# A change to a kernel

A Trainium2 kernel in raw Bass. Each change is traced through the code before it is run; then its result is given, and at the end why.

## The inputs

From the reference program:

~~~python
kernel_name = 'mk_conv_preact_d2_conv_nchw1024_r2_9e8e17'
~~~

The reference program's inputs, by name, type and shape:

~~~text
x: float32 [16, 512, 32, 32]
L0_conv_W: float32 [8, 64, 576]
L0_conv_b: float32 [8, 64]
L1_conv_conv1_w: float32 [128, 512]
L1_conv_conv1_b: float32 [128]
L1_conv_bn1_g: float32 [128]
L1_conv_bn1_b: float32 [128]
L1_conv_bn1_m: float32 [128]
L1_conv_bn1_v: float32 [128]
L1_conv_off_w: float32 [18, 128, 3, 3]
L1_conv_off_b: float32 [18]
L1_conv_dconv_w: float32 [128, 128, 3, 3]
L1_conv_dconv_b: float32 [128]
L1_conv_bn2_g: float32 [128]
L1_conv_bn2_b: float32 [128]
L1_conv_bn2_m: float32 [128]
L1_conv_bn2_v: float32 [128]
L1_conv_conv2_w: float32 [512, 128]
L1_conv_conv2_b: float32 [512]
L1_conv_bn3_g: float32 [512]
L1_conv_bn3_b: float32 [512]
L1_conv_bn3_m: float32 [512]
L1_conv_bn3_v: float32 [512]
~~~

## The kernel

This version passes the check below. Parts that the changes do not touch are left out, as marked.

~~~python
import concourse.bass as bass
from concourse import mybir
from contextlib import ExitStack
def build_program(nc, x, w_group, b_group, w_in, w_off, b_off, w_def, w_out, bn, eye, fold, blocks, offset_fold,
                  grid, tables, out):
    f32, f16, i32, u32 = mybir.dt.float32, mybir.dt.float16, mybir.dt.int32, mybir.dt.uint32
    ALU = mybir.AluOpType
    ACT = mybir.ActivationFunctionType
    IMAGES, CHANNELS, HEIGHT, WIDTH = 16, 512, 32, 32
    PIX = HEIGHT * WIDTH
    HALF = PIX // 2
    HROWS = HEIGHT // 2
    QUADS = CHANNELS // 128
    GROUPS = 8
    GIN = CHANNELS // GROUPS
    TAPS = 9
    PITCH = WIDTH + 2
    PLANE = PITCH * (HEIGHT + 2)
    TILES = 9
    ROWS = TILES * 128
    HPLANE = PITCH * (HEIGHT + 3)
    NDX = ROWS + PITCH
    CH = 128
    OFFS = 2 * TAPS
    CHUNKS = 2 * TAPS
    SHIFT = 2
    RING = 3
    TBUFS = 3
    PER = 4
    ROW = 4 * CH
    COLS = PIX // GIN
    EPS = 1e-5
    ctx = ExitStack()
    with ctx:
        def sb(name, shape, dt):
            return ctx.enter_context(nc.sbuf_tensor("sb_" + name, shape, dt))
        def sem(name):
            return ctx.enter_context(nc.semaphore(name))
# ... lines 39 to 67 left out
        bn_s = sb("bn_s", [128, 6], f32)
        bn_t = sb("bn_t", [128, 6], f32)
# ... lines 70 to 74 left out
        gs2 = sb("gs2", [128, QUADS, 6], f32)
        h_bias = sb("h_bias", [128, 1], f32)
# ... lines 77 to 86 left out
        banks = [ctx.enter_context(nc.psum_tensor(f"bank{n}", [128, 512], f32)) for n in range(8)]
# ... lines 88 to 92 left out
        shift_ps = small_ps[:, 32:33]
# ... lines 94 to 110 left out
        var1_done = sem("var1_done")
        root1_done = sem("root1_done")
        scale1_done = sem("scale1_done")
        norm1_done = sem("norm1_done")
        low1_done = sem("low1_done")
        stats2_done = sem("stats2_done")
        agg2_chain = sem("agg2_chain")
        mean2_done = sem("mean2_done")
        read2_done = sem("read2_done")
        chain2 = sem("chain2")
        var2_done = sem("var2_done")
        root2_done = sem("root2_done")
        scale2_done = sem("scale2_done")
        w1_done = sem("w1_done")
        shift_done = sem("shift_done")
        bias_done = sem("bias_done")
        conv_done = sem("conv_done")
        conv_out = sem("conv_out")
        shuf_done = sem("shuf_done")
# ... lines 130 to 138 left out
        off_done = sem("off_done")
        off_out = sem("off_out")
        offT_done = sem("offT_done")
# ... lines 142 to 155 left out
        N_CONSTS = 14
        def count(per, image, n):
            total = image * per + n
            return max(total, 0) if isinstance(image, int) else total
        def run(eng, step):
            for t in (-2, -1, 0, 1):
                step(t, t % 2, t >= 1, t >= 0, t >= -1, True)
            with eng.Fori(1, IMAGES // 2 - 1) as j:
                for u in (0, 1):
                    step(2 * j + u, u, True, True, True, True)
            step(IMAGES - 2, 0, True, True, True, False)
            step(IMAGES - 1, 1, True, True, False, False)
            step(IMAGES, 0, True, False, False, False)
        UNITS = [
            [("c", 0, 0), ("c", 0, 1)], [("c", 1, 0), ("c", 1, 1)], [("s", 0, 0), ("c", 2, 0)],
            [("s", 0, 1), ("c", 2, 1)], [("c", 3, 0), ("c", 3, 1)], [("s", 1, 0), ("c", 4, 0)],
            [("s", 1, 1), ("c", 4, 1)], [("c", 5, 0), ("c", 5, 1)], [("s", 2, 0), ("c", 6, 0)],
            [("s", 2, 1), ("c", 6, 1)], [("c", 7, 0), ("c", 7, 1)], [("s", 3, 0)], [("s", 3, 1)],
        ] + [[]] * 5
        IN_CONV = {11: (0, 1), 12: (2,), 13: (3,)}
        TABLE_SLOTS = {14: range(0, 2), 15: range(2, 5), 16: range(5, 8), 17: range(8, 9)}
        SUM_SLOTS = (2, 3, 4, 5)
        APPLY_SLOTS = (8, 9, 10, 12)
        def plane(ap, row, col, nrows):
            v = ap[:, row * PITCH:(row + nrows) * PITCH]
            return v.rearrange("p (r c) -> p r c", c=PITCH)[:, :, col:col + WIDTH]
        block = ctx.enter_context(nc.Block())
        @block.sync
        def _(sp):
            sp.wait_ge(zeroed, 1)
            for dst, src in ((raw_wg[0:64, :], w_group), (raw_wg[64:128, :], w_group), (bias0[0:64, :], b_group),
                             (w1[:, :], w_in), (raw_wo, w_off), (bias_off[0:OFFS, :], b_off), (wd[:, :], w_def),
                             (w2[:, :], w_out), (bn_sb[:, :, :], bn), (eye_sb[:, :], eye), (fold_sb[:, :], fold),
                             (blocks_sb[:, :], blocks), (ofold_sb[:, :], offset_fold), (grid_sb[:, :], grid)):
                sp.dma_start(dst, src).then_inc(consts_in, 16)
            def step(t, u, tail, b, a2, a1):
                last, nxt, new = t - 1, t + 1, t + 2
                def store(image, half, q):
                    sp.wait_ge(sum_done, count(2 * QUADS, image, half * QUADS + q + 1))
                    dst = out[bass.ds(image, 1), q].rearrange("a p n -> (a p) n")
                    sp.dma_start(dst[:, half * HALF:(half + 1) * HALF], res[:, q, :]).then_inc(stored[q], 16)
                if a1:
                    sp.wait_ge(mid_done, count(2 * QUADS, t, 2 * QUADS))
                    for q in range(QUADS):
                        sp.dma_start(x_in[:, u, q, :], x[bass.ds(new, 1), q].rearrange("a p n -> (a p) n"))\
                          .then_inc(x_loaded[u][q], 16)
                for q in range(QUADS if tail else 0):
                    store(last, 1, q)
                for s in range(CHUNKS):
                    for m in TABLE_SLOTS.get(s, ()) if a2 else ():
                        sp.wait_ge(tile_out, count(TILES, nxt, m + 1))
                        sp.dma_start(tables[(u + 1) % 2][m * 128:(m + 1) * 128, :], table_sb[:, m % TBUFS, :])\
                          .then_inc(tile_stored[m % TBUFS], 16)
                    if b and 0 <= s - SHIFT - 2 - TAPS + 1 < QUADS:
                        store(t, 0, s - SHIFT - 2 - TAPS + 1)
            run(sp, step)
            for q in range(QUADS):
                sp.wait_ge(stored[q], 16 * IMAGES * 2)
        @block.gpsimd
        def _(pool):
            def step(t, u, tail, b, a2, a1):
                if not b:
                    return
                pool.wait_ge(pos_done, count(1, t, 1))
                for n in range(TBUFS):
                    pool.wait_ge(tile_stored[n], count(16 * TILES // TBUFS, t, 16 * TILES // TBUFS))
                for c in range(CHUNKS):
                    half, k = divmod(c, TAPS)
                    pool.wait_ge(val_done, count(CHUNKS, t, c - RING + 1))
                    pool.sem_inc(pool_passed, 1)
                    for i in range(PER):
                        pool.indirect_dma_start(
                            out=rows[:, (c % RING) * PER + i, :], out_offset=None, in_=tables[u],
                            in_offset=bass.IndirectOffsetOnAxis(
                                ap=ridx[:, u, half * PER + i, k:k + 1].bitcast(u32), axis=0),
                        ).then_inc(gathered[c % RING], 16)
            run(pool, step)
        @block.scalar
        def _(act):
# ... lines 235 to 244 left out
            def step(t, u, tail, b, a2, a1):
                last, nxt, new = t - 1, t + 1, t + 2
                pn = (u + 1) % 2
                def chunk_at(s, lag):
                    v = s - SHIFT - lag
                    if v >= 0:
                        return (t, v) if b else (None, None)
                    return (last, v + CHUNKS) if tail and v + CHUNKS >= 0 else (None, None)
                def value_out(image, c):
                    act.wait_ge(valT_done, count(CHUNKS, image, c + 1))
                    act.wait_ge(def_done, count(CHUNKS, image, c - 1))
                    nc.scalar.activation(valT[:, c % 2, :], valT_ps[c % 2][:, :], ACT.Copy).then_inc(val_out, 1)
                def deform_out(image, half):
                    act.wait_ge(def_done, count(CHUNKS, image, TAPS * (half + 1)))
                    act.wait_ge(out_done, count(2 * QUADS, image, half * QUADS))
                    nc.scalar.activation(mid[:, :], def_ps[:, :], ACT.Identity, bias=bn_t[:, 1:2],
                                         scale=bn_s[:, 1:2]).then_inc(d_out, 1)
                def relu_out(image, half, q):
                    act.wait_ge(out_done, count(2 * QUADS, image, half * QUADS + q + 1))
                    act.wait_ge(stored[q], count(32, image, 16 * half))
                    nc.scalar.activation(res[:, q, :], out_ps[:, :], ACT.Relu, bias=bn_t[:, 2 + q:3 + q],
                                         scale=bn_s[:, 2 + q:3 + q]).then_inc(relu_done, 1)
                def conv_to_sbuf(g, half):
                    act.wait_ge(conv_done, count(2 * GROUPS, nxt, 2 * g + half + 1))
                    act.wait_ge(shuf_done, count(2 * QUADS, nxt, 2 * ((g - 3) // 2) + 2 if g >= 3 else 0))
                    if g == 2:
                        act.wait_ge(offT_done, count(1, nxt, 0))
                    nc.scalar.activation(conv_sb[:, g % 3, half * HALF:(half + 1) * HALF], pair_ps[half][:, :],
                                         ACT.Identity, bias=bias0[:, g:g + 1]).then_inc(conv_out, 1)
                def sums1_of(q):
                    act.wait_ge(x_loaded[u][q], (new - u) * 8 + 16)
                    if q == 0:
                        act.wait_ge(low1_done, count(2 * QUADS, new, 0))
                        act.wait_ge(mean1_done, count(1, new, 0))
                    for n, func in enumerate((ACT.Identity, ACT.Square)):
                        act.wait_ge(sums_done, count(2 * QUADS, new, 2 * q + n))
                        nc.scalar.activation(norm1[:, :], x_in[:, u, q, :], func,
                                             accum_out=sums1[:, n, q:q + 1]).then_inc(sums_done, 1)
                def apply1(q):
                    act.wait_ge(scale1_done, count(1, new, 1))
                    act.wait_ge(low1_done, count(2 * QUADS, new, 2 * q))
                    nc.scalar.activation(norm1[:, :], x_in[:, u, q, :], ACT.Identity, bias=gs1[:, 4, q:q + 1],
                                         scale=gs1[:, 3, q:q + 1]).then_inc(norm1_done, 1)
                    act.wait_ge(conv_done, count(2 * GROUPS, nxt, 4 * q + 4))
                    for e in (0, 1):
                        p = slice(64 * e, 64 * e + 64)
                        nc.scalar.activation(
                            plane(split1[p, 2 * q + e, :], 1, 1, HEIGHT),
                            x_in[p, u, q, :].rearrange("p (r c) -> p r c", c=WIDTH), ACT.Identity,
                            bias=gs1[p, 4, q:q + 1], scale=gs1[p, 3, q:q + 1]).then_inc(norm1_done, 1)
                def root2(q):
                    act.wait_ge(var2_done, count(QUADS, nxt, q + 1))
                    nc.scalar.activation(gs2[:, q, 2:3], gs2[:, q, 1:2], ACT.Sqrt, bias=eps_sb[:, 0:1])\
                      .then_inc(root2_done, 1)
                def scale_w1(q):
                    act.wait_ge(scale2_done, count(QUADS, nxt, q + 1))
                    act.wait_ge(in_done, count(2, nxt, 0))
                    w = slice(q * CH, (q + 1) * CH)
                    nc.scalar.activation(w1_norm[:, w], w1[:, w], ACT.Identity, scale=gs2[:, q, 3:4])\
                      .then_inc(w1_done, 1)
                def h_out():
                    act.wait_ge(bias_done, count(1, nxt, 1))
                    act.wait_ge(tile_done, count(TILES, nxt, 0))
                    act.wait_ge(h_low, count(1, nxt, 0))
                    act.wait_ge(diff_done, count(3, nxt, 0))
                    for half in (0, 1):
                        act.wait_ge(in_done, count(2, nxt, half + 1))
                        nc.scalar.activation(
                            plane(h_sb[:, :], 1 + half * HROWS, 1, HROWS),
                            pair_ps[half][:, :].rearrange("p (r c) -> p r c", c=WIDTH), ACT.Relu,
                            bias=h_bias[:, 0:1], scale=bn_s[:, 0:1]).then_inc(h_done, 1)
                    act.wait_ge(h_done, count(2, nxt, 2))
                    act.wait_ge(off_done, count(2, nxt, 0))
                    nc.scalar.activation(h_split[:, 0, :], h_sb[:, :], ACT.Copy).then_inc(h_high, 1)
                def tile_to_sbuf(m):
                    act.wait_ge(tile_done, count(TILES, nxt, m + 1))
                    act.wait_ge(tile_stored[m % TBUFS], count(16 * TILES // TBUFS, nxt, 16 * (m // TBUFS)))
                    nc.scalar.activation(table_sb[:, m % TBUFS, :], shuf_ps[:, :], ACT.Copy).then_inc(tile_out, 1)
                def offsets_out(half):
                    act.wait_ge(off_done, count(2, nxt, half + 1))
                    act.wait_ge(offT_done, count(1, nxt, 0))
                    nc.scalar.activation(offs_sb[:, half * HALF:(half + 1) * HALF], pair_ps[half][0:2 * OFFS, :],
                                         ACT.Identity, bias=bias_off[0:2 * OFFS, 0:1]).then_inc(off_out, 1)
                for s in range(CHUNKS):
                    image, c = chunk_at(s, 2)
                    if image is not None and c % TAPS == TAPS - 1:
                        deform_out(image, c // TAPS)
                    convs = [unit for unit in UNITS[s] if unit[0] == "c"] if a2 else []
                    if convs:
                        conv_to_sbuf(*convs[0][1:])
                    if a2 and s in (5, 8, 11, 13):
                        root2((5, 8, 11, 13).index(s))
                    if a2 and s in (6, 9, 12, 14):
                        if s < 13:
                            scale_w1((6, 9, 12).index(s))
                    if a1 and s == 7:
                        act.wait_ge(var1_done, count(1, new, 1))
                        nc.scalar.activation(gs1[:, 2, :], gs1[:, 1, :], ACT.Sqrt, bias=eps_sb[:, 0:1])\
                          .then_inc(root1_done, 1)
                    image, c = chunk_at(s, 0)
                    if image is not None:
                        value_out(image, c)
                    if a2 and s == 13:
                        scale_w1(3)
                    if a2 and s == 14:
                        h_out()
                    for m in TABLE_SLOTS.get(s, ()) if a2 else ():
                        tile_to_sbuf(m)
                        if m == 4:
                            offsets_out(0)
                    if a1 and s in SUM_SLOTS:
                        sums1_of(SUM_SLOTS.index(s))
                    if a1 and s in APPLY_SLOTS:
                        apply1(APPLY_SLOTS.index(s))
                    for unit in convs[1:]:
                        conv_to_sbuf(*unit[1:])
                    for q in range(QUADS):
                        image, c = chunk_at(s, 2 + q)
                        if image is not None and c % TAPS == TAPS - 1:
                            relu_out(image, c // TAPS, q)
                    if a2 and s == CHUNKS - 1:
                        offsets_out(1)
            run(act, step)
        @block.vector
        def _(dve):
            nc.vector.memset(bias0[:, :], 0.0)
            nc.vector.memset(bias_off[:, :], 0.0).then_inc(zeroed, 1)
            nc.vector.memset(split1[:, :, :].rearrange("p a b -> p (a b)").bitcast(f32), 0.0)
            nc.vector.memset(h_sb[:, :], 0.0)
            nc.vector.memset(eps_sb[:, :], EPS).then_inc(zeroed, 1)
            dve.wait_ge(bn_sqrt, 1)
            nc.vector.reciprocal(bn_t[:, :], bn_tmp[:, :]).then_inc(bn_chain, 1)
            dve.wait_ge(bn_chain, 1)
            nc.vector.tensor_tensor(bn_s[:, :], bn_t[:, :], bn_sb[:, :, 0], ALU.mult)
            nc.vector.tensor_tensor(bn_tmp[:, :], bn_sb[:, :, 4], bn_sb[:, :, 2], ALU.subtract).then_inc(bn_chain, 1)
            dve.wait_ge(bn_chain, 2)
            nc.vector.tensor_tensor(bn_t[:, :], bn_tmp[:, :], bn_s[:, :], ALU.mult).then_inc(bn_chain, 1)
            dve.wait_ge(bn_chain, 3)
            nc.vector.tensor_tensor(bn_t[:, :], bn_t[:, :], bn_sb[:, :, 1], ALU.add).then_inc(bn_chain, 1)
            dve.wait_ge(w_high, 1)
            for g in range(GROUPS):
# ... lines 386 to 389 left out
            def step(t, u, tail, b, a2, a1):
                last, nxt, new = t - 1, t + 1, t + 2
                pn = (u + 1) % 2
                def chunk_at(s, lag):
                    v = s - SHIFT - lag
                    if v >= 0:
                        return (t, u, v) if b else (None, None, None)
                    return (last, pn, v + CHUNKS) if tail and v + CHUNKS >= 0 else (None, None, None)
                def interpolate(image, parity, c):
                    half, k = divmod(c, TAPS)
                    first = (c % RING) * PER
                    dve.wait_ge(gathered[c % RING],
                                count(16 * PER * CHUNKS // RING, image, 16 * PER * (c // RING + 1)))
                    for i in range(PER):
                        r = rows[:, first + i, :]
                        op = nc.vector.scalar_tensor_tensor(
                            r[:, 0:2 * CH], r[:, 2 * CH:4 * CH], frac[:, parity, half * PER + i, k, 0:1],
                            r[:, 0:2 * CH], ALU.mult, ALU.add)
                    op.then_inc(lerp_y, 1)
                    dve.wait_ge(valT_done, count(CHUNKS, image, c - 1))
                    dve.wait_ge(lerp_y, count(CHUNKS, image, c + 1))
                    for i in range(PER):
                        r = rows[:, first + i, :]
                        op = nc.vector.scalar_tensor_tensor(
                            val[:, c % 2, i * CH:(i + 1) * CH], r[:, CH:2 * CH],
                            frac[:, parity, half * PER + i, k, 1:2], r[:, 0:CH], ALU.mult, ALU.add)
                    op.then_inc(val_done, 1)
                def add_residual(image, parity, half, q):
                    dve.wait_ge(relu_done, count(2 * QUADS, image, half * QUADS + q + 1))
                    nc.vector.tensor_tensor(res[:, q, :], res[:, q, :],
                                            x_mid[:, parity, q, half * HALF:(half + 1) * HALF], ALU.add)\
                      .then_inc(sum_done, 1)
                def variance1():
                    dve.wait_ge(mean1_done, count(1, new, 1))
                    nc.vector.tensor_scalar(gs1[:, 0:2, :].rearrange("p a b -> p (a b)"), stat1_ps, 1.0 / PIX, None,
                                            ALU.mult).then_inc(read1_done, 1)
                    dve.wait_ge(read1_done, count(1, new, 1))
                    nc.vector.tensor_tensor(gs1[:, 5, :], gs1[:, 0, :], gs1[:, 0, :], ALU.mult).then_inc(chain1, 1)
                    dve.wait_ge(chain1, count(2, new, 1))
                    nc.vector.tensor_tensor(gs1[:, 1, :], gs1[:, 1, :], gs1[:, 5, :], ALU.subtract)\
                      .then_inc(var1_done, 1)
                def scale1():
                    dve.wait_ge(root1_done, count(1, new, 1))
                    nc.vector.reciprocal(gs1[:, 3, :], gs1[:, 2, :]).then_inc(chain1, 1)
                    dve.wait_ge(chain1, count(2, new, 2))
                    nc.vector.scalar_tensor_tensor(gs1[:, 4, :], gs1[:, 0, :], -1.0, gs1[:, 3, :], ALU.mult,
                                                   ALU.mult).then_inc(scale1_done, 1)
                def low1(q):
                    for e in (0, 1):
                        p, o = slice(64 * e, 64 * e + 64), slice(64 - 64 * e, 128 - 64 * e)
                        dve.wait_ge(norm1_done, count(3 * QUADS, new, 3 * q + e + 2))
                        nc.vector.tensor_tensor(
                            plane(split1[o, 2 * q + e, :], 1, 1, HEIGHT),
                            norm1[p, :].rearrange("p (r c) -> p r c", c=WIDTH),
                            plane(split1[p, 2 * q + e, :], 1, 1, HEIGHT), ALU.subtract).then_inc(low1_done, 1)
                def add_shuffled(q, half):
                    dve.wait_ge(shuf_done, count(2 * QUADS, nxt, 2 * q + half + 1))
                    dve.wait_ge(sum_done, count(2 * QUADS, last, half * QUADS + q + 1))
                    h = slice(half * HALF, (half + 1) * HALF)
                    nc.vector.tensor_tensor(x_mid[:, pn, q, h], shuf_ps[:, :], x_in[:, pn, q, h], ALU.add)\
                      .then_inc(mid_done, 1)
                def statistics2(q):
                    dve.wait_ge(mid_done, count(2 * QUADS, nxt, 2 * q + 2))
                    for a in (0, 1):
                        op = nc.vector.bn_stats(raw2[:, a, :], x_mid[:, pn, q, a * HALF:(a + 1) * HALF])
                    op.then_inc(agg2_chain, 1)
                    dve.wait_ge(agg2_chain, count(2 * QUADS, nxt, 2 * q + 1))
                    dve.sem_inc(dve_passed, 1)
                    nc.vector.bn_aggr(mv2[:, q, :], raw2[:, :, :]).then_inc(agg2_chain, 1)
                    dve.wait_ge(agg2_chain, count(2 * QUADS, nxt, 2 * q + 2))
                    nc.vector.scalar_tensor_tensor(mv2[:, q, 1:2], mv2[:, q, 0:1], mv2[:, q, 0:1], mv2[:, q, 1:2],
                                                   ALU.mult, ALU.add).then_inc(stats2_done, 1)
                def variance2(q):
                    dve.wait_ge(mean2_done, count(QUADS, nxt, q + 1))
                    nc.vector.tensor_copy(gs2[:, q, 0:2], stat2_ps[:, 2 * q:2 * q + 2]).then_inc(read2_done, 1)
                    dve.wait_ge(read2_done, count(QUADS, nxt, q + 1))
                    nc.vector.tensor_tensor(gs2[:, q, 5:6], gs2[:, q, 0:1], gs2[:, q, 0:1], ALU.mult)\
                      .then_inc(chain2, 1)
                    dve.wait_ge(chain2, count(2 * QUADS, nxt, 2 * q + 1))
                    nc.vector.tensor_tensor(gs2[:, q, 1:2], gs2[:, q, 1:2], gs2[:, q, 5:6], ALU.subtract)\
                      .then_inc(var2_done, 1)
                def scale2(q):
                    dve.wait_ge(root2_done, count(QUADS, nxt, q + 1))
                    nc.vector.reciprocal(gs2[:, q, 3:4], gs2[:, q, 2:3]).then_inc(chain2, 1)
                    dve.wait_ge(chain2, count(2 * QUADS, nxt, 2 * q + 2))
                    nc.vector.scalar_tensor_tensor(gs2[:, q, 4:5], gs2[:, q, 0:1], -1.0, gs2[:, q, 3:4], ALU.mult,
                                                   ALU.mult).then_inc(scale2_done, 1)
                def differences():
                    dve.wait_ge(h_high, count(1, nxt, 1))
                    nc.vector.tensor_tensor(h_split[:, 1, :], h_sb[:, :], h_split[:, 0, :], ALU.subtract)\
                      .then_inc(h_low, 1)
                    dve.wait_ge(tile_done, count(TILES, nxt, 0))
                    nc.vector.tensor_tensor(dx, h_sb[:, 1:NDX + 1], h_sb[:, 0:NDX], ALU.subtract)\
                      .then_inc(diff_done, 1)
                    nc.vector.tensor_tensor(dy, h_sb[:, PITCH:PITCH + ROWS], h_sb[:, 0:ROWS], ALU.subtract)\
                      .then_inc(diff_done, 1)
                    dve.wait_ge(diff_done, count(3, nxt, 1))
                    nc.vector.tensor_tensor(dxy, dx[:, PITCH:PITCH + ROWS], dx[:, 0:ROWS], ALU.subtract)\
                      .then_inc(diff_done, 1)
                def coordinates():
                    dve.wait_ge(offT_done, count(1, t, 1))
                    nc.vector.tensor_tensor(pos[:, :], offT_ps[:, :], grid_sb[:, :], ALU.add).then_inc(pos_chain, 1)
                    dve.wait_ge(pos_chain, count(8, t, 1))
                    nc.vector.tensor_scalar(pos[:, :], pos[:, :], -1.0, float(HEIGHT), ALU.max, ALU.min)\
                      .then_inc(pos_chain, 1)
                    dve.wait_ge(pos_chain, count(8, t, 2))
                    nc.vector.tensor_copy(posi[:, :], pos[:, :]).then_inc(pos_chain, 1)
                    dve.wait_ge(pos_chain, count(8, t, 3))
                    nc.vector.tensor_copy(posf[:, :], posi[:, :]).then_inc(pos_chain, 1)
                    dve.wait_ge(pos_chain, count(8, t, 4))
                    nc.vector.tensor_tensor(posg[:, :], posf[:, :], pos[:, :], ALU.is_gt).then_inc(pos_chain, 1)
                    dve.wait_ge(pos_chain, count(8, t, 5))
                    nc.vector.tensor_tensor(posf[:, :], posf[:, :], posg[:, :], ALU.subtract).then_inc(pos_chain, 1)
                    dve.wait_ge(pos_chain, count(8, t, 6))
                    nc.vector.tensor_scalar(posf[:, :], posf[:, :], float(HEIGHT - 1), None, ALU.min)\
                      .then_inc(pos_chain, 1)
                    dve.wait_ge(pos_chain, count(8, t, 7))
                    yx = posf[:, :].rearrange("p (a b c) -> p a b c", b=TAPS, c=2)
                    row = posg[:, 0:8 * TAPS].rearrange("p (a b) -> p a b", b=TAPS)
                    nc.vector.scalar_tensor_tensor(row, yx[:, :, :, 0], float(PITCH), yx[:, :, :, 1], ALU.mult,
                                                   ALU.add).then_inc(pos_chain, 1)
                    dve.wait_ge(pos_chain, count(8, t, 8))
                    nc.vector.tensor_scalar(ridx[:, u, :, :], row, float(PITCH + 1), None, ALU.add)
                    nc.vector.tensor_tensor(frac[:, u, :, :, :].rearrange("p a b c -> p (a b c)"), pos[:, :],
                                            posf[:, :], ALU.subtract).then_inc(pos_done, 1)
                for s in range(CHUNKS):
                    image, parity, c = chunk_at(s, 0)
                    if image is not None:
                        interpolate(image, parity, c)
                    if b and s == 0:
                        coordinates()
                    if a2 and s == 14:
                        differences()
                    if a2 and s in (5, 8, 11):
                        variance2((5, 8, 11).index(s))
                    if a2 and s in (6, 9, 12, 13):
                        scale2((6, 9, 12, 13).index(s))
                    if a2 and s == 13:
                        dve.wait_ge(shift_done, count(1, nxt, 1))
                        nc.vector.tensor_scalar(h_bias[:, :], shift_ps, bn_s[:, 0:1], bn_t[:, 0:1], ALU.mult, ALU.add)\
                          .then_inc(bias_done, 1)
                    if a1 and s == 7:
                        variance1()
                    if a1 and s == 8:
                        scale1()
                    if a1 and s - 1 in APPLY_SLOTS:
                        low1(APPLY_SLOTS.index(s - 1))
                    for q in range(QUADS):
                        image, parity, c = chunk_at(s, 2 + q)
                        if image is not None and c % TAPS == TAPS - 1:
                            add_residual(image, parity, c // TAPS, q)
                    for unit in UNITS[s] if a2 else []:
                        if unit[0] == "s":
                            add_shuffled(*unit[1:])
                            if unit[2] == 1:
                                statistics2(unit[1])
                    if a2 and s == 12:
                        variance2(3)
            run(dve, step)
        @block.tensor
        def _(pe):
            pe.wait_ge(w_low, 1)
            def step(t, u, tail, b, a2, a1):
                last, nxt, new = t - 1, t + 1, t + 2
                pn = (u + 1) % 2
                def chunk_at(s, lag):
                    v = s - SHIFT - lag
                    if v >= 0:
                        return (t, v) if b else (None, None)
                    return (last, v + CHUNKS) if tail and v + CHUNKS >= 0 else (None, None)
                def transpose_values(image, c):
                    pe.wait_ge(val_done, count(CHUNKS, image, c + 1))
                    pe.wait_ge(val_out, count(CHUNKS, image, c - 1))
                    for i in range(PER):
                        op = nc.tensor.transpose(valT_ps[c % 2][:, i * CH:(i + 1) * CH],
                                                 val[:, c % 2, i * CH:(i + 1) * CH], eye_sb[:, :])
                    op.then_inc(valT_done, 1)
                def deform(image, c):
                    half, k = divmod(c, TAPS)
                    pe.wait_ge(val_out, count(CHUNKS, image, c + 1))
                    if k == 0:
                        pe.wait_ge(d_out, count(2, image, half))
                    nc.tensor.matmul(def_ps[:, :], wd[:, k * CH:(k + 1) * CH], valT[:, c % 2, :], start=k == 0,
                                     stop=k == TAPS - 1).then_inc(def_done, 1)
                def out_conv(image, half, q):
                    if q == 0:
                        pe.wait_ge(d_out, count(2, image, half + 1))
                    pe.wait_ge(relu_done, count(2 * QUADS, image, half * QUADS + q))
                    nc.tensor.matmul(out_ps[:, :], w2[:, q * 128:(q + 1) * 128], mid[:, :], start=True, stop=True)\
                      .then_inc(out_done, 1)
                def mean1():
                    pe.wait_ge(sums_done, count(2 * QUADS, new, 2 * QUADS))
                    if a2:
                        pe.wait_ge(read2_done, count(QUADS, nxt, 1))
                    nc.tensor.matmul(stat1_ps, blocks_sb[:, :], sums1[:, :, :].rearrange("p a b -> p (a b)"),
                                     start=True, stop=True).then_inc(mean1_done, 1)
                def mean2(q):
                    pe.wait_ge(stats2_done, count(QUADS, nxt, q + 1))
                    if q == 0:
                        pe.wait_ge(pos_done, count(1, nxt, 0))
                    elif q == 1 and a1:
                        pe.wait_ge(read1_done, count(1, new, 1))
                    else:
                        pe.wait_ge(read2_done, count(QUADS, nxt, q))
                    nc.tensor.matmul(stat2_ps[:, 2 * q:2 * q + 2], blocks_sb[:, :], mv2[:, q, :], start=True,
                                     stop=True).then_inc(mean2_done, 1)
                def group_conv(g, half):
                    pe.wait_ge(low1_done, count(2 * QUADS, nxt, g + 1))
                    n = 2 * g + half
                    if n >= 2:
                        pe.wait_ge(conv_out, count(2 * GROUPS, nxt, n - 1))
                    else:
                        pe.wait_ge(off_out, count(2, nxt, 0))
                    for k in range(TAPS):
                        ky, kx = divmod(k, 3)
                        op = nc.tensor.matmul(pair_ps[half][:, :], wg[:, g, k, :],
                                              plane(split1[:, g, :], ky + half * HROWS, kx, HROWS),
                                              start=k == 0, stop=k == TAPS - 1)
                    op.then_inc(conv_done, 1)
                def shuffle(q, half):
                    pe.wait_ge(conv_out, count(2 * GROUPS, nxt, 4 * q + 4))
                    if q == half == 0:
                        pe.wait_ge(tile_out, count(TILES, nxt, 0))
                    else:
                        pe.wait_ge(mid_done, count(2 * QUADS, nxt, 2 * q + half))
                    for e in (0, 1):
                        for jj in range(COLS // 2):
# ... lines 617 to 621 left out
                    op.then_inc(shuf_done, 1)
                def in_conv(q):
                    pe.wait_ge(w1_done, count(QUADS, nxt, q + 1))
                    for half in (0, 1):
                        if q == 0:
                            pe.wait_ge(conv_out, count(2 * GROUPS, nxt, 2 * GROUPS - 1 + half))
                        op = nc.tensor.matmul(pair_ps[half][:, :], w1_norm[:, q * CH:(q + 1) * CH],
                                              x_mid[:, pn, q, half * HALF:(half + 1) * HALF], start=q == 0,
                                              stop=q == QUADS - 1)
                        if q == QUADS - 1:
                            op.then_inc(in_done, 1)
                def shift_product():
                    pe.wait_ge(scale2_done, count(QUADS, nxt, QUADS))
                    for q in range(QUADS):
                        op = nc.tensor.matmul(shift_ps, w1[:, q * CH:(q + 1) * CH], gs2[:, q, 4:5], start=q == 0,
                                              stop=q == QUADS - 1)
                    op.then_inc(shift_done, 1)
                def table_tile(m):
                    pe.wait_ge(tile_out, count(TILES, nxt, m))
                    if m == 0:
                        pe.wait_ge(mid_done, count(2 * QUADS, nxt, 2 * QUADS))
                        pe.wait_ge(diff_done, count(3, nxt, 3))
                    r = slice(m * 128, (m + 1) * 128)
                    for i, src in enumerate((h_sb[:, r], dx[:, r], dy[:, r], dxy[:, r])):
                        op = nc.tensor.transpose(shuf_ps[:, i * CH:(i + 1) * CH], src, eye_sb[:, :])
                    op.then_inc(tile_done, 1)
                def offset_conv(m):
                    for n in range(4 * m, 4 * m + 4):
                        half, r = divmod(n, 2 * TAPS)
                        k, part = divmod(r, 2)
                        ky, kx = divmod(k, 3)
                        if n == 0:
                            pe.wait_ge(h_high, count(1, nxt, 1))
                            pe.wait_ge(h_low, count(1, nxt, 1))
                        op = nc.tensor.matmul(pair_ps[half][0:2 * OFFS, :], wo[:, k, :],
                                              plane(h_split[:, part, :], ky + half * HROWS, kx, HROWS),
                                              start=r == 0, stop=r == 2 * TAPS - 1)
                        if r == 2 * TAPS - 1:
                            op.then_inc(off_done, 1)
                def transpose_offsets():
                    pe.wait_ge(off_out, count(2, t, 2))
                    for i in range(8):
                        op = nc.tensor.matmul(offT_ps[:, i * OFFS:(i + 1) * OFFS], offs_sb[:, i * 128:(i + 1) * 128],
                                              ofold_sb[:, :], start=True, stop=True)
                    op.then_inc(offT_done, 1)
                for s in range(CHUNKS):
                    if b and s == 0:
                        transpose_offsets()
                    units = UNITS[s] if a2 else []
                    for unit in units[:1]:
                        (group_conv if unit[0] == "c" else shuffle)(*unit[1:])
                    if a2 and s == 13:
                        shift_product()
                    early = 1 if s > 14 else 0
                    if a2 and s in TABLE_SLOTS and early:
                        m = TABLE_SLOTS[s][0]
                        offset_conv(m)
                        table_tile(m)
                    image, c = chunk_at(s, 0)
                    if image is not None:
                        transpose_values(image, c)
                    if a2 and s in (4, 7, 10):
                        mean2(s // 3 - 1)
                    if a1 and s == 6:
                        mean1()
                    for q in range(QUADS):
                        image, c = chunk_at(s, 2 + q)
                        if image is not None and c % TAPS == TAPS - 1:
                            out_conv(image, c // TAPS, q)
                    for unit in units[1:]:
                        (group_conv if unit[0] == "c" else shuffle)(*unit[1:])
                    if a2:
                        for q in IN_CONV.get(s, ()):
                            in_conv(q)
                    if a2 and s == 12:
                        mean2(3)
                    if a2 and s in TABLE_SLOTS:
                        for m in TABLE_SLOTS[s][early:]:
                            offset_conv(m)
                            table_tile(m)
                    image, c = chunk_at(s, 1)
                    if image is not None:
                        deform(image, c)
            run(pe, step)
def constants():
    import numpy as np
    eye = np.eye(128, dtype=np.float32)
    fold = np.concatenate([np.eye(64, dtype=np.float32)] * 2)
    blocks = np.kron(np.eye(8, dtype=np.float32), np.full((16, 16), 1 / 16, np.float32))
# ... lines 711 to 718 left out
def kernel(x, L0_conv_W, L0_conv_b, L1_conv_conv1_w, L1_conv_conv1_b, L1_conv_bn1_g, L1_conv_bn1_b, L1_conv_bn1_m,
# ... lines 720 to 725 left out
    def wide(*vectors):
        return np.stack([np.asarray(v).reshape(-1, 128).T for v in vectors], axis=-1)
# ... lines 728 to 745 left out
    args = [nc.dram_tensor(name, a.shape, mybir.dt.from_np(a.dtype), kind="ExternalInput").ap()
            for name, a in arrays.items()]
    tables = [nc.dram_tensor(f"table{n}", (9 * 128, 512), mybir.dt.float32, kind="Internal").ap() for n in (0, 1)]
    out = nc.dram_tensor("out", (16, 4, 128, 1024), mybir.dt.float32, kind="ExternalOutput").ap()
# ... lines 750 to 753 left out
~~~

## The check

Each version is built for the chip and then run in the instruction-level simulator with its race detector on. The run must end, and the outputs must be finite and agree with the reference within bounds. A version can fail by a data race, a semaphore race, a deadlock, NaN or inf, wrong values, a read of memory that it has not written, or a refusal by the build. The simulator fills memory that was never written with NaN and refuses most reads of bytes that still belong to an earlier tile.

## Change 1, to the kernel above

~~~diff
--- before.py
+++ after.py
@@ -167,13 +167,15 @@
             step(IMAGES - 1, 1, True, True, False, False)
             step(IMAGES, 0, True, False, False, False)
         UNITS = [
-            [("c", 0, 0), ("c", 0, 1)], [("c", 1, 0), ("c", 1, 1)], [("s", 0, 0), ("c", 2, 0)],
-            [("s", 0, 1), ("c", 2, 1)], [("c", 3, 0), ("c", 3, 1)], [("s", 1, 0), ("c", 4, 0)],
-            [("s", 1, 1), ("c", 4, 1)], [("c", 5, 0), ("c", 5, 1)], [("s", 2, 0), ("c", 6, 0)],
-            [("s", 2, 1), ("c", 6, 1)], [("c", 7, 0), ("c", 7, 1)], [("s", 3, 0)], [("s", 3, 1)],
+            [("c", 0, 0), ("c", 0, 1)], [("c", 1, 0), ("c", 1, 1)], [("c", 2, 0), ("s", 0, 0)],
+            [("c", 2, 1), ("c", 3, 0)], [("s", 0, 1), ("c", 3, 1)], [("c", 4, 0), ("s", 1, 0)],
+            [("c", 4, 1), ("s", 1, 1)], [("c", 5, 0), ("c", 5, 1)], [("c", 6, 0), ("s", 2, 0)],
+            [("c", 6, 1), ("s", 2, 1)], [("c", 7, 0), ("c", 7, 1)], [("s", 3, 0)], [("s", 3, 1)],
         ] + [[]] * 5
-        IN_CONV = {11: (0, 1), 12: (2,), 13: (3,)}
-        TABLE_SLOTS = {14: range(0, 2), 15: range(2, 5), 16: range(5, 8), 17: range(8, 9)}
+        MEAN2, VAR2, ROOT2, SCALE2, W1 = (5, 7, 10, 12), (6, 8, 11, 12), (7, 9, 11, 13), (8, 10, 12, 13), (9, 11, 12, 13)
+        IN_CONV = {11: (0,), 12: (1,), 13: (2, 3)}
+        DIFF_SLOT = 14
+        TABLE_SLOTS = {15: range(0, 3), 16: range(3, 6), 17: range(6, 9)}
         SUM_SLOTS = (2, 3, 4, 5)
         APPLY_SLOTS = (8, 9, 10, 12)
         def plane(ap, row, col, nrows):
@@ -206,8 +208,8 @@
                         sp.wait_ge(tile_out, count(TILES, nxt, m + 1))
                         sp.dma_start(tables[(u + 1) % 2][m * 128:(m + 1) * 128, :], table_sb[:, m % TBUFS, :])\
                           .then_inc(tile_stored[m % TBUFS], 16)
-                    if b and 0 <= s - SHIFT - 2 - TAPS + 1 < QUADS:
-                        store(t, 0, s - SHIFT - 2 - TAPS + 1)
+                    if b and 0 <= s - SHIFT - 3 - TAPS + 1 < QUADS:
+                        store(t, 0, s - SHIFT - 3 - TAPS + 1)
             run(sp, step)
             for q in range(QUADS):
                 sp.wait_ge(stored[q], 16 * IMAGES * 2)
@@ -320,23 +322,27 @@
                     act.wait_ge(tile_done, count(TILES, nxt, m + 1))
                     act.wait_ge(tile_stored[m % TBUFS], count(16 * TILES // TBUFS, nxt, 16 * (m // TBUFS)))
                     nc.scalar.activation(table_sb[:, m % TBUFS, :], shuf_ps[:, :], ACT.Copy).then_inc(tile_out, 1)
-                def offsets_out(half):
-                    act.wait_ge(off_done, count(2, nxt, half + 1))
-                    act.wait_ge(offT_done, count(1, nxt, 0))
+                def offsets_out(image, half):
+                    act.wait_ge(off_done, count(2, image, half + 1))
+                    act.wait_ge(offT_done, count(1, image, 0))
                     nc.scalar.activation(offs_sb[:, half * HALF:(half + 1) * HALF], pair_ps[half][0:2 * OFFS, :],
                                          ACT.Identity, bias=bias_off[0:2 * OFFS, 0:1]).then_inc(off_out, 1)
                 for s in range(CHUNKS):
                     image, c = chunk_at(s, 2)
                     if image is not None and c % TAPS == TAPS - 1:
                         deform_out(image, c // TAPS)
-                    convs = [unit for unit in UNITS[s] if unit[0] == "c"] if a2 else []
-                    if convs:
-                        conv_to_sbuf(*convs[0][1:])
-                    if a2 and s in (5, 8, 11, 13):
-                        root2((5, 8, 11, 13).index(s))
-                    if a2 and s in (6, 9, 12, 14):
-                        if s < 13:
-                            scale_w1((6, 9, 12).index(s))
+                    late = [unit for unit in UNITS[s - 1][1:] if unit[0] == "c"] if a2 and s else []
+                    for unit in late:
+                        conv_to_sbuf(*unit[1:])
+                    for unit in UNITS[s][:1] if a2 else []:
+                        if unit[0] == "c":
+                            conv_to_sbuf(*unit[1:])
+                    if b and s == 0:
+                        offsets_out(t, 1)
+                    if a2 and s in ROOT2:
+                        root2(ROOT2.index(s))
+                    if a2 and s in W1:
+                        scale_w1(W1.index(s))
                     if a1 and s == 7:
                         act.wait_ge(var1_done, count(1, new, 1))
                         nc.scalar.activation(gs1[:, 2, :], gs1[:, 1, :], ACT.Sqrt, bias=eps_sb[:, 0:1])\
@@ -344,26 +350,20 @@
                     image, c = chunk_at(s, 0)
                     if image is not None:
                         value_out(image, c)
-                    if a2 and s == 13:
-                        scale_w1(3)
-                    if a2 and s == 14:
+                    if a2 and s == DIFF_SLOT:
                         h_out()
                     for m in TABLE_SLOTS.get(s, ()) if a2 else ():
                         tile_to_sbuf(m)
-                        if m == 4:
-                            offsets_out(0)
+                        if m == 5:
+                            offsets_out(nxt, 0)
                     if a1 and s in SUM_SLOTS:
                         sums1_of(SUM_SLOTS.index(s))
                     if a1 and s in APPLY_SLOTS:
                         apply1(APPLY_SLOTS.index(s))
-                    for unit in convs[1:]:
-                        conv_to_sbuf(*unit[1:])
                     for q in range(QUADS):
                         image, c = chunk_at(s, 2 + q)
                         if image is not None and c % TAPS == TAPS - 1:
                             relu_out(image, c // TAPS, q)
-                    if a2 and s == CHUNKS - 1:
-                        offsets_out(1)
             run(act, step)
         @block.vector
         def _(dve):
@@ -516,18 +516,10 @@
                     image, parity, c = chunk_at(s, 0)
                     if image is not None:
                         interpolate(image, parity, c)
-                    if b and s == 0:
-                        coordinates()
-                    if a2 and s == 14:
-                        differences()
-                    if a2 and s in (5, 8, 11):
-                        variance2((5, 8, 11).index(s))
-                    if a2 and s in (6, 9, 12, 13):
-                        scale2((6, 9, 12, 13).index(s))
-                    if a2 and s == 13:
-                        dve.wait_ge(shift_done, count(1, nxt, 1))
-                        nc.vector.tensor_scalar(h_bias[:, :], shift_ps, bn_s[:, 0:1], bn_t[:, 0:1], ALU.mult, ALU.add)\
-                          .then_inc(bias_done, 1)
+                    if a2 and s in VAR2[:3]:
+                        variance2(VAR2.index(s))
+                    if a2 and s in SCALE2:
+                        scale2(SCALE2.index(s))
                     if a1 and s == 7:
                         variance1()
                     if a1 and s == 8:
@@ -535,7 +527,7 @@
                     if a1 and s - 1 in APPLY_SLOTS:
                         low1(APPLY_SLOTS.index(s - 1))
                     for q in range(QUADS):
-                        image, parity, c = chunk_at(s, 2 + q)
+                        image, parity, c = chunk_at(s, 3 + q)
                         if image is not None and c % TAPS == TAPS - 1:
                             add_residual(image, parity, c // TAPS, q)
                     for unit in UNITS[s] if a2 else []:
@@ -543,8 +535,16 @@
                             add_shuffled(*unit[1:])
                             if unit[2] == 1:
                                 statistics2(unit[1])
-                    if a2 and s == 12:
+                    if b and s == 0:
+                        coordinates()
+                    if a2 and s == VAR2[3]:
                         variance2(3)
+                    if a2 and s == SCALE2[3]:
+                        dve.wait_ge(shift_done, count(1, nxt, 1))
+                        nc.vector.tensor_scalar(h_bias[:, :], shift_ps, bn_s[:, 0:1], bn_t[:, 0:1], ALU.mult, ALU.add)\
+                          .then_inc(bias_done, 1)
+                    if a2 and s == DIFF_SLOT:
+                        differences()
             run(dve, step)
         @block.tensor
         def _(pe):
@@ -599,7 +599,7 @@
                     if n >= 2:
                         pe.wait_ge(conv_out, count(2 * GROUPS, nxt, n - 1))
                     else:
-                        pe.wait_ge(off_out, count(2, nxt, 0))
+                        pe.wait_ge(off_out, count(2, nxt, half - 1))
                     for k in range(TAPS):
                         ky, kx = divmod(k, 3)
                         op = nc.tensor.matmul(pair_ps[half][:, :], wg[:, g, k, :],
@@ -665,23 +665,21 @@
                                               ofold_sb[:, :], start=True, stop=True)
                     op.then_inc(offT_done, 1)
                 for s in range(CHUNKS):
-                    if b and s == 0:
-                        transpose_offsets()
                     units = UNITS[s] if a2 else []
                     for unit in units[:1]:
                         (group_conv if unit[0] == "c" else shuffle)(*unit[1:])
+                    if b and s == 0:
+                        transpose_offsets()
                     if a2 and s == 13:
                         shift_product()
-                    early = 1 if s > 14 else 0
-                    if a2 and s in TABLE_SLOTS and early:
-                        m = TABLE_SLOTS[s][0]
-                        offset_conv(m)
-                        table_tile(m)
+                    if a2 and s in TABLE_SLOTS:
+                        offset_conv(TABLE_SLOTS[s][0])
+                        table_tile(TABLE_SLOTS[s][0])
                     image, c = chunk_at(s, 0)
                     if image is not None:
                         transpose_values(image, c)
-                    if a2 and s in (4, 7, 10):
-                        mean2(s // 3 - 1)
+                    if a2 and s in MEAN2[:3]:
+                        mean2(MEAN2.index(s))
                     if a1 and s == 6:
                         mean1()
                     for q in range(QUADS):
@@ -690,15 +688,13 @@
                             out_conv(image, c // TAPS, q)
                     for unit in units[1:]:
                         (group_conv if unit[0] == "c" else shuffle)(*unit[1:])
-                    if a2:
-                        for q in IN_CONV.get(s, ()):
-                            in_conv(q)
-                    if a2 and s == 12:
+                    for q in IN_CONV.get(s, ()) if a2 else ():
+                        in_conv(q)
+                    if a2 and s == MEAN2[3]:
                         mean2(3)
-                    if a2 and s in TABLE_SLOTS:
-                        for m in TABLE_SLOTS[s][early:]:
-                            offset_conv(m)
-                            table_tile(m)
+                    for m in TABLE_SLOTS.get(s, ())[1:] if a2 else ():
+                        offset_conv(m)
+                        table_tile(m)
                     image, c = chunk_at(s, 1)
                     if image is not None:
                         deform(image, c)
~~~

### Trace

**Step 1. The hunks in order.**
- `UNITS` is reordered. Some slots are now (conv, shuffle) or (conv, conv). This touches `pair_ps`, `conv_sb`, `shuf_ps`, `conv_done`, `conv_out` and `shuf_done`.
- New tuples: `MEAN2` (5,7,10,12), `VAR2` (6,8,11,12), `ROOT2` (7,9,11,13), `SCALE2` (8,10,12,13), `W1` (9,11,12,13). `IN_CONV` and `TABLE_SLOTS` move, and `DIFF_SLOT` is 14.
- SP: half-0 stores move one slot later (`sum_done`, `stored`).
- ACT: `offsets_out` takes an image. Half 1 moves to slot 0 of the next step and half 0 follows tile 5. Second-unit convs are evacuated one slot late, and root and scale_w1 slots come from the tuples.
- DVE: the order of variance2, scale2, coordinates, h_bias and differences changes, and add_residual has lag 3+q.
- PE: the `off_out` wait becomes `half - 1`, transpose_offsets comes after the first unit, and the table, mean2 and in_conv placement changes.

**Step 2. Do the convs still alternate safely on `pair_ps`?**
PE order is c00, c01, c10, c11, c20, s00, c21, c30, s01, c31, c40, s10, c41, s11, c50, c51, c60, s20, c61, s21, c70, c71, s30, s31. ACT evacuates c00 in slot 0, c01 and c10 in slot 1, c11 and c20 in 2, c21 in 3, c30 in 4, c31 and c40 in 5, c41 in 6, c50 in 7, c51 and c60 in 8, c61 in 9, c70 in 10, and c71 in 11. This is the same sequence.
For c30, n=6 waits for `conv_out` 5, which is c20 in ACT slot 2. For c70, n=14 waits for 13, which is c60. `conv_out, count(2 * GROUPS, nxt, n - 1)` closes this.

**Step 3. Can a late evacuation and a shuffle wait for each other?**
c30 waits for `shuf_done` 2 (s00 and s01). s01 is PE's first unit of slot 4 and needs `conv_out` 4 and `mid_done` 1, both met by slot 2. c50 in ACT slot 7 needs `shuf_done` 4, which s11 gives in PE slot 6. c70 in slot 10 needs 6, which s21 gives in slot 9. s30 in slot 11 needs `conv_out` 16, and c71 is evacuated at the top of ACT slot 11. No cycle appears.

**Step 4. Is `pair_ps[1]` overwritten before half 1 of the offsets is read?**
Two `off_out` increments belong to each image. c00 waits for 2·nxt−1, which image t's half 0 gives in slot 16 of the previous step. c01 waits for 2·nxt, which `offsets_out(t, 1)` gives in slot 0. PE's transpose_offsets needs `count(2, t, 2)`, the same value. ACT gets there after evacuating c00, which PE has already issued. For nxt=0 both waits clamp to 0.
How `offs_sb` is allocated is left out. The `g == 2` wait on `offT_done` remains, and nothing is concluded about aliases.

**Step 5. Residuals and stores with one more slot of lag.**
Half 0 lands in DVE slots 13 to 16, and half 1 in slots 4 to 7 of the next step. `add_shuffled(0, 1)` in slot 4 waits for the previous image's `sum_done` 5. The add_residual loop stands above the units in that slot, so the increment is already issued. `add_shuffled(1, 1)` in slot 6 needs the residual of slot 5. SP stores in slots 13 to 16, matching DVE.

**Step 6. The small PSUM regions.**
mean2(0) is in PE slot 5 and variance2(0) in DVE slot 6. mean1 in PE slot 6 waits for `read2_done` 1, and variance1 is in DVE slot 7. mean2(1) in PE slot 7 waits for `read1_done`. Each write follows the read before it through a semaphore, so no bank conflict shows here.

**Step 7. Do the counts inside variance2 and scale2 survive the new slots?**
Both functions increment `chain2`, and each waits for an absolute count:
- variance2(q) issues `ALU.mult).then_inc(chain2, 1)`, then `dve.wait_ge(chain2, count(2 * QUADS, nxt, 2 * q + 1))`.
- scale2(q) issues the reciprocal with `.then_inc(chain2, 1)`, then waits for `2 * q + 2`.

So the numbers require the DVE order var0, scale0, var1, scale1, var2, scale2, var3, scale3.
Under the old slots, var0 is at 5, scale0 at 6, var1 at 8, scale1 at 9, var2 at 11, scale2 at 12 ahead of var3 at the end of 12, and scale3 at 13. The counts 1 to 8 are met in turn.

**Step 8. The new slots by hand, at t=−1.**
This is the first step with a2 true, and nxt is 0.
- Slot 6: `s in VAR2[:3]` gives variance2(0). `chain2` goes from 0 to 1, and the wait for 1 passes.
- Slot 7: neither function runs. ACT's root2(0) finds `var2_done` at 1 and runs.
- Slot 8: 8 is in `VAR2[:3]` with index 1, and 8 is in `SCALE2` with index 0. The code puts `variance2(VAR2.index(s))` first.

variance2(1) needs `mean2_done` 2 and `read2_done` 2. PE's mean2(1) in slot 7 supplies the first, after statistics2(1) in DVE slot 6 and read1 in DVE slot 7. The multiply then takes `chain2` from 1 to 2. The next wait asks for `count(8, 0, 3)` = 3.
The missing increment is the reciprocal in scale2(0), printed after variance2(1) in the same slot of the same engine's stream. DVE cannot reach it.

**Step 9. Could another increment satisfy that wait?**
In the printed code `chain2` is incremented only in these two DVE functions. scale1 and variance1 use `chain1`. The omitted part of the vector block is before `step`, in the weight preparation. Nothing printed there or on another engine adds to `chain2`, and the printed setup gives no reason for an offset: the old order matched exactly from zero. DVE stops for ever at 2 against 3.

**Step 10. Who stops with it?**
ACT's root2(1) in slot 9 needs `var2_done` 2, and scale_w1(0) in slot 9 needs `scale2_done` 1. PE's mean2(2) needs later statistics. scale1 in DVE slot 8 also lies behind the blocked wait. Timing does not matter, since the blocked instruction waits for one later in its own queue. The Trainium skill's hang page describes this as an unsatisfiable set of semaphore waits.

**Step 11. Remaining places.**
`TABLE_SLOTS` covers tiles 0 to 8 once. `offsets_out(nxt, 0)` follows offset_conv(4), which raises `off_done`. in_conv(2) and in_conv(3) in slot 13 have their w1 scalings at ACT slots 12 and 13. h_bias in slot 13 follows shift_product. Coordinates at the end of slot 0 still precede the gathers through `pos_done`. No other fault was found.

**Step 12. Weighing.**
The `chain2` inversion is certain on every schedule and is met in step t=−1, slot 8, before any output is stored. No race or value fault was found ahead of it. The forecast is a hang, with DVE waiting for `chain2` ≥ 3 while it holds 2.

Verdict before the run: it deadlocks (chance of passing: 2 in 100).

### Result

The version deadlocked.

~~~text
DeadlockException: Deadlock detected!
simulate(): machine quiescent with 45 timeline(s) still parked — deadlock:
  core 0 I-2263: parked on SemWait { wait: SyncWait { sync_type: semaphore, id: 122, ant_name: Some("scale1_done"), wait_mode: sem_ge_imm, wait_value: Some(2), wait_reg: None }, receive_overhead_ns: 4 }
  core 0 I-4071: parked on SemWait { wait: SyncWait { sync_type: semaphore, id: 129, ant_name: Some("chain2"), wait_mode: sem_ge_imm, wait_value: Some(3), wait_reg: None }, receive_overhead_ns: 7 }
  core 0 I-505: parked on SemWait { wait: SyncWait { sync_type: semaphore, id: 155, ant_name: Some("pos_done"), wait_mode: sem_ge_imm, wait_value: Some(1), wait_reg: None }, receive_overhead_ns: 8 }
  core 0 I-6733: parked on SemWait { wait: SyncWait { sync_type: semaphore, id: 139, ant_name: Some("mid_done"), wait_mode: sem_ge_imm, wait_value: Some(5), wait_reg: None }, receive_overhead_ns: 29 }
[cut]
~~~

## Trying a fix

Steps 7 and 8 found this. The DVE line parked on `chain2` at 3 is variance2(1) in slot 8, with scale2(0) behind it; `scale1_done` 2 is ACT's apply1(0), and `mid_done` 5 PE's shuffle(2, 1). A repair must issue scale2 before variance2 where slots coincide.

~~~diff
--- before.py
+++ after.py
@@ -517,8 +517,8 @@
                     if image is not None:
                         interpolate(image, parity, c)
+                    if a2 and s in SCALE2:
+                        scale2(SCALE2.index(s))
                     if a2 and s in VAR2[:3]:
                         variance2(VAR2.index(s))
-                    if a2 and s in SCALE2:
-                        scale2(SCALE2.index(s))
                     if a1 and s == 7:
                         variance1()
~~~

DVE now runs var0 in slot 6, scale0 and var1 in 8, scale1 in 10, var2 in 11, scale2 then var3 in 12, and scale3 in 13, so `chain2` meets 1 to 8 in turn. The new risk is that slot 8 first waits for `root2_done` 1, which ACT gives in slot 7 from `var2_done` 1 of DVE slot 6. The later slots, never reached before, and the left-out allocations could still hide a fault; none shows in the printed waits. Chance of passing: 88 in 100.

The patched version passed the check.

The pass confirms that calling scale2 first in slot 8 ends the hang and that the printed schedule then runs through; the patched version was not run on a chip. The patch cures the fault. It gives up only the order of the two calls: variance2(1) now stands behind the wait for `root2_done` 1. "A repair must issue scale2 before variance2 where slots coincide" is too strong: a separate semaphore for each function, with its own counts, would also remove this wait and leave variance2(1) first in slot 8.

## Why change 1 failed

The rule comes from the code: `chain2` carries absolute counts, `2 * q + 1` and `2 * q + 2`, that fit only strict alternation of variance2 and scale2, ties within a slot included. The starting kernel kept it because its two functions never met with the later variance2 first. A chip would hang too: the wait can never be satisfied, which the Trainium skill's page on hangs lists as a cause.

The trace in hindsight. The forecast was right. Steps 7 and 8 decided it, and both hold: the alternation that `chain2` needs, then the hand run of slot 8. Step 9 ruled out any other incrementer in the printed code, and the failing run bears this out for the left-out vector lines too.

Step 10 names waits that lie behind the blocked one, but not where the other engines parked. ACT stopped in slot 8 at apply1(0), before root2(1), and PE at shuffle(2, 1) in slot 9, before mean2(2). Its remark on scale1 explains the first of these.

Step 4 left open how `offs_sb` is allocated. The failing run stopped too early to test it, but the patched version keeps the same placement of its writes and passed. No second fault showed.

To carry over. When a change moves calls between slots and two functions share one counting semaphore with absolute values, write out the new call order on that engine, ties within a slot included, and recount the semaphore at each wait.
